# A change to a kernel

A Trainium2 kernel in raw Bass. Each change is traced through the code before it is run; then its result is given, and at the end why.

## The inputs

The reference program's inputs, by name, type and shape:

~~~text
L0_attn_x: float32 [1, 2048, 256]
L0_attn_q_a_w: float32 [682, 256]
L0_attn_q_a_ln: float32 [682]
L0_attn_q_b_w: float32 [2048, 682]
L0_attn_kv_a_w: float32 [96, 256]
L0_attn_kv_a_ln: float32 [32]
L0_attn_kv_b_w: float32 [3072, 32]
L0_attn_o_w: float32 [256, 2048]
L0_ffn_gate_w: float32 [256, 32]
L0_ffn_w_gate: float32 [32, 256, 176]
L0_ffn_w_up: float32 [32, 256, 176]
L0_ffn_w_down: float32 [32, 176, 256]
L0_ffn_sw_gate: float32 [256, 352]
L0_ffn_sw_up: float32 [256, 352]
L0_ffn_sw_down: float32 [352, 256]
L0_c: float32 [1, 256]
L0_wmod: float32 [256, 1536]
~~~

## The kernel

This version passes the check below. Parts that the changes do not touch are left out, as marked.

~~~python
from contextlib import ExitStack
import numpy as np
import concourse.bass as bass
from concourse import mybir
F32 = mybir.dt.float32
F32R = mybir.dt.float32r
F16 = mybir.dt.float16
I32 = mybir.dt.int32
U32 = mybir.dt.uint32
ALU = mybir.AluOpType
ACT = mybir.ActivationFunctionType
AX = mybir.AxisListType
ds = bass.ds
P = 128
S = 2048
D = 256
T = S // P
DK = D // P
H = 16
ROPE = 64
HALF = ROPE // 2
C = 32
# ... lines 23 to 29 stand in the diff
HC = H * C
QC = 512
E = 32
TOPK = 6
GROUPS = 4
EPG = E // GROUPS
M = 176
MH = M // 2
RW = D + 1 + TOPK
# ... lines 39 to 46 stand in the diff
C_SCALE = 16.0
CP = 64
NB = 8
class Chain:
    def __init__(self, engine, semaphore):
        self.engine, self.semaphore, self.before, self.now = engine, semaphore, 0, 0
# ... lines 53 to 58 stand in the diff
        self.before, self.now = self.start + i * each, 0
    def leave(self, end, unit=1):
        assert self.now == self.each * unit, (self.now, self.each, unit)
        self.before, self.now = self.start + end * self.each, 0
def program(nc, a, out):
    top = ExitStack()
    with top:
        def sb(stack, name, cols, dt=F32, parts=P):
            return stack.enter_context(nc.sbuf_tensor(name, [parts, cols], dt))
        x = sb(top, "x", T * D)
        ident = sb(top, "ident", P)
        ones = sb(top, "ones", P)
        mod = sb(top, "mod", 6 * D)
        wov = sb(top, "wov", 4 * D)
        cbar = sb(top, "cbar", T * HC)
        sizes = {"gate": DK * E, "lower": P, "limits": E * T, "numbers": 1, "tokens": T, "own": SLOT_TILES, "regions": E}
        routing = [sb(top, name, cols) for name, cols in sizes.items()]
        slots_dram = nc.dram_tensor("expert_rows", [E * S + 4 * P, RW], F32, kind="Internal").ap()
        ranked_dram = nc.dram_tensor("ranked_out", [SLOT_TILES * P + TOPK * S, D], F32, kind="Internal").ap()
        att = ExitStack()
        with att:
            hT = sb(att, "hT", DK * S)
# ... lines 81 to 94 stand in the diff
            return st.enter_context(nc.sbuf_tensor(name, [P, cols], dt))
        def pb(name, banks=1):
            return st.enter_context(nc.psum_tensor(name, [P, 512 * banks], F32))
# ... lines 98 to 107 stand in the diff
        lnkv = sb("lnkv", C)
        fold = sb("fold", H * KA)
# ... lines 110 to 114 left out
        hbuf = sb("hbuf", 2 * D)
        hTb = sb("hTb", 2 * D)
# ... lines 117 to 119 left out
        ckv = cbar[:, 5120:5120 + T * KA]
        junk = sb("junk", 512)
        ssq = sb("ssq", T * 3)
# ... lines 123 to 132 stand in the diff
        ld_x = sem("ld_x")
        ld_mod = sem("ld_mod")
        ld_w = sem("ld_w")
# ... lines 136 to 152 left out
        sums_ready = sem("sums_ready")
        roots_ready = sem("roots_ready")
# ... lines 155 to 160 stand in the diff
        fold_ready = sem("fold_ready")
        a_mm = sem("a_mm")
# ... lines 163 to 170 left out
        def _(sp):
            sp.sem_inc(a_mm, 2)
# ... lines 173 to 177 left out
            sp.dma_start(wqaT[:, :].rearrange("p (k n) -> p k n", k=DK),
                         a["wqaT"].rearrange("(k p) n -> p k n", p=P)).then_inc(ld_w, 16)
# ... lines 180 to 187 stand in the diff
            sp.dma_start(lnq[:, :], a["lnq"]).then_inc(ld_w, 16)
            sp.dma_start(woT, a["woT"]).then_inc(ld_w, 16)
            sp.dma_start(wv, a["wv"]).then_inc(fold_ready, 16)
            sp.wait_ge(consts, 4)
            sp.dma_start(fold[ROPE:P, :].rearrange("p (h n) -> p h n", h=H)[:, :, ROPE:KA],
                         a["wk"].rearrange("p (h n) -> p h n", h=H)).then_inc(fold_ready, 16)
            with sp.Fori(0, H // 2) as trip_no:
                h = trip_no * 2
                for u in range(2):
                    sp.wait_ge(a_mm, h + u + 1)
                    sp.dma_start(wqb[:, u * QR:(u + 1) * QR],
                                 a["wqb"][:, ds((h + u) * QR, QR)]).then_inc(ld_qb[u], 16)
        @block.gpsimd
        def _(gp):
            step = Chain(gp, pool)
            step(gp.memset(ident[:, :], 0.0))
# ... lines 204 to 217 stand in the diff
            act.activation(ccol[:, DK:2 * DK], ccol[:, 0:DK], ACT.Exp, scale=-1.0).then_inc(exp_c, 1)
            act.wait_ge(var_ready, 1)
            act.activation(rstd[:, :], tmp16[:, 0:T], ACT.Sqrt).then_inc(rstd_ready, 1)
            def keep_turned(n, u):
                act.wait_ge(ht_mm, n + 3)
                act.wait_ge(kv_mm, n + 1)
                act.copy(hTb[:, u * D:(u + 1) * D], pt[u][:, 0:D]).then_inc(ht_ready, 1)
                act.copy(hT[:, :].rearrange("p (k s) -> p k s", k=DK)[:, :, ds(n * P, P)],
                         pt[u][:, 0:D].rearrange("p (k s) -> p k s", k=DK)).then_inc(ht_ready, 1)
            def squares(n, u):
# ... lines 228 to 232 left out
                act.activation(junk[:, ds(n * C, C)], ckv[:, ds(n * KA + ROPE, C)], ACT.Square,
                               accum_out=ssq[:, ds(n * 3 + 2, 1)]).then_inc(squares_ready, 1)
# ... lines 235 to 246 left out
            with act.Fori(0, H // 2) as trip_no:
                h = trip_no * 2
                for u in range(2):
                    act.wait_ge(a_mm, h + u + 3)
                    for r in range(RT):
                        n = P if r < RT - 1 else RL
                        src = pw[u][0:n, (r // 3) * 512 + (r % 3) * KA:(r // 3) * 512 + (r % 3 + 1) * KA]
# ... lines 254 to 263 left out
        def _(v):
# ... lines 265 to 322 left out
            v.tensor_scalar(tmp16[:, 0:T], tmp16[:, 0:T], 1.0 / QR, 1e-6, ALU.mult, ALU.add).then_inc(sums_ready, 1)
            v.tensor_scalar(tmp16[:, T:2 * T], s3[:, :, 2], 1.0 / C, 1e-6, ALU.mult, ALU.add).then_inc(sums_ready, 1)
            v.wait_ge(roots_ready, 2)
            step(v.reciprocal(rq[:, :], rq[:, :]))
# ... lines 327 to 358 stand in the diff
                for j in range(4):
                    last = v.tensor_scalar(diag[g % 2][:, j * P:(j + 1) * P], ident[:, :],
                                           rq[:, 4 * g + j:4 * g + j + 1], None, ALU.mult)
                last.then_inc(diag_ready, 1)
            for g in range(2):
# ... lines 364 to 373 stand in the diff
                v.wait_ge(ov_mm, g + 1)
                v.tensor_tensor(wov[:, g * D:(g + 1) * D], pk[g % 2][:, 0:D], mod[:, 2 * D:3 * D],
                                ALU.mult).then_inc(ov_used, 1)
        @block.tensor
        def _(pe):
# ... lines 379 to 388 left out
            pe.wait_ge(ld_w, 16 * NLW)
            for s in (ht_mm, kv_mm, squares_ready, kv_ready):
                pe.sem_inc(s, 2)
            def turn(n, u):
                pe.wait_ge(h_ready, n + 1)
                for k in range(DK):
                    last = pe.transpose(pt[u][:, k * P:(k + 1) * P], hbuf[:, u * D + k * P:u * D + (k + 1) * P],
                                        ident[:, :])
                last.then_inc(ht_mm, 1)
# ... lines 398 to 419 left out
            pe.wait_ge(squares_ready, T + 2)
# ... lines 421 to 431 stand in the diff
                    pe.wait_ge(ld_qb[u], 8 * (h - u) + 16)
                    pe.wait_ge(a_used, h + 1)
                    for r in range(RT):
# ... lines 435 to 441 stand in the diff
            for n in range(3 * DK):
                c, k = n // DK, n % DK
                if n < T // 4:
                    pe.wait_ge(diag_ready, n + 1)
                    if n >= 2:
                        pe.wait_ge(rq_used, n - 1)
# ... lines 448 to 457 left out
            pe.wait_ge(k_used, T // 4 + 1)
            for g in range(4):
                if g >= 2:
                    pe.wait_ge(ov_used, g - 1)
                for j in range(4):
                    h = 4 * g + j
# ... lines 464 to 470 stand in the diff
            return st.enter_context(nc.sbuf_tensor(name, [P, cols], dt))
        def pb(name, cols=QC):
# ... lines 473 to 495 stand in the diff
        x_mm = sem("x_mm")
        x_used = sem("x_used")
        q_ready = sem("q_ready")
        max_mm = sem("max_mm")
        max_used = sem("max_used")
        neg_ready = sem("neg_ready")
        s_mm = sem("s_mm")
        p_ready = sem("p_ready")
        lo_ready = sem("lo_ready")
        o_mm = sem("o_mm")
        o_copied = sem("o_copied")
# ... lines 507 to 535 stand in the diff
            for k in range(DK):
# ... lines 537 to 540 left out
            sp.wait_ge(zeroed, 16 * (E * S // (4 * P) + 1 + DK + 6))
        @block.gpsimd
# ... lines 543 to 551 stand in the diff
                    n = h * STEPS + s
                    gp.wait_ge(p_ready, n + 3)
                    gp.wait_ge(o_mm, n + 1)
                    gp.tensor_tensor(prob_lo[s % NB][:, :], prob[s % 2][:, :], prob_hi[s % NB][:, :],
                                     ALU.subtract).then_inc(lo_ready, 1)
        @block.scalar
# ... lines 558 to 564 stand in the diff
                    act.wait_ge(s_mm, n + 1)
                    act.wait_ge(lo_ready, n + 1)
                    act.wait_ge(o_mm, n + 1)
                    act.activation(prob[s % 2][:, :], p_s[s % 2][:, :], ACT.Exp, bias=prob_scale[:, :],
# ... lines 569 to 576 stand in the diff
            with act.Fori(0, H - 1) as h:
                head(h)
            head(H - 1, more=False)
# ... lines 580 to 609 stand in the diff
            def turn(half, h, use):
                v.wait_ge(x_mm, use + 1)
                src = p_x[:, :].rearrange("p (b s n) -> p b s n", b=4, s=2)
                r = recip[:, :].rearrange("p (b s n) -> p b s n", b=4, s=2)
                step(v.reciprocal(r, src[:, :, :, C:C + 1]))
                dst = cbar[:, half * 8 * HC:(half + 1) * 8 * HC].rearrange("p (s b n) -> p b s n", s=2, b=4)
                v.tensor_tensor(dst[:, :, :, ds(h * C, C)], src[:, :, :, 0:C], r.to_broadcast([P, 4, 2, C]),
                                ALU.mult).then_inc(x_used, 1)
# ... lines 618 to 647 stand in the diff
            with v.Fori(1, H - 1) as h:
                step.before, step.now = start + (h - 1) * STEPS_V, 0
                half_head(h, 0)
                half_head(h, 1)
                assert step.now == STEPS_V
            step.before, step.now = start + (H - 2) * STEPS_V, 0
# ... lines 654 to 684 stand in the diff
                pe.wait_ge(o_copied, m + 2)
                pe.wait_ge(x_used, use + 1)
                for b in range(4):
                    last = pe.transpose(p_x[:, b * P:(b + 1) * P], att_t[:, b * P:(b + 1) * P], ident[:, :])
                last.then_inc(x_mm, 1)
# ... lines 690 to 703 stand in the diff
                if kt == 0:
                    pe.wait_ge(o_copied, m + 1)
                for part, (cc, pp) in enumerate(((c_hi, prob_hi[kt % NB]), (c_lo, prob_hi[kt % NB]),
                                                 (c_hi, prob_lo[kt % NB]))):
                    for j in range(2):
                        last = pe.matmul(p_o[j * CP:(j + 1) * CP, :], cc[:, kt * CP:(kt + 1) * CP],
                                         pp[:, j * QC:(j + 1) * QC], start=(kt == 0 and part == 0),
                                         stop=(kt == 15 and part == 2))
# ... lines 712 to 750 stand in the diff
                half_head(h, 0)
# ... lines 752 to 758 stand in the diff
        weight = outer.enter_context(nc.sbuf_tensor("weight", [P, T * 8], F32))
        mixture(nc, a, x, ident, mod, wov, cbar, routing, weight, slots_dram, ranked_dram)
        combine(nc, x, weight, ranked_dram, out)
def mixture(nc, a, x, ident, mod, wov, cbar, routing, weight, slots_dram, ranked_dram):
    st = ExitStack()
    with st:
        def sb(name, cols, dt=F32, parts=P):
            return st.enter_context(nc.sbuf_tensor(name, [parts, cols], dt))
        def pb(name):
            return st.enter_context(nc.psum_tensor(name, [P, 512], F32))
        def sem(name):
            return st.enter_context(nc.semaphore(name))
        U = 8
        UNITS = 2 * T
        PADG = 16
        PADE = E + 8
        GROUP = ((0, 2), (2, 8), (8, 16))
        gate, lower, limits, numbers, tokens, own, regions = routing
        ones = sb("ones2", P)
# ... lines 778 to 791 left out
        slot = sb("slot", T * 8, U32)
# ... lines 793 to 814 left out
        rows = [sb(f"rows{n}", RW) for n in range(U)]
# ... lines 816 to 839 left out
        x_used = sem("x_used3")
# ... lines 841 to 882 left out
        def _(sp):
# ... lines 884 to 908 left out
        def _(gp):
# ... lines 910 to 942 left out
        def _(act):
# ... lines 944 to 956 left out
            for t in range(T + 2):
# ... lines 958 to 965 left out
                for g, (first, last) in enumerate(GROUP):
                    if last + 1 == t:
                        cols = slice(first * E, last * E)
# ... lines 969 to 1033 left out
            def scores(g):
                first, last = GROUP[g]
                n = last - first
                cols = slice(first * E, last * E)
                v.wait_ge(sc_ready, g + 1)
                step(v.tensor_scalar(sc[:, cols], sc[:, cols], 1.0, None, ALU.add))
                step(v.reciprocal(sc[:, cols], sc[:, cols]))
                step(v.tensor_reduce(t3(gpad, PADG)[:, first:last, 0:GROUPS], by_group(sc[:, cols], n), AX.X, ALU.max))
# ... lines 1042 to 1224 left out
        def _(pe):
# ... lines 1226 to 1232 left out
            def project(t):
                pe.wait_ge(ct_ready, t + 1)
                if t >= 2:
                    pe.wait_ge(x_used, t - 1)
                for g in range(4):
                    last = pe.matmul(p_y[t % 2][:, 0:D], ctb[t % 2][:, g * P:(g + 1) * P], wov[:, g * D:(g + 1) * D],
                                     start=(g == 0), stop=(g == 3))
                last.then_inc(att_mm, 1)
# ... lines 1241 to 1257 left out
            def positions(g):
# ... lines 1259 to 1265 left out
                wide = lambda z, m: z.rearrange("p (t e) -> p t e", t=1).to_broadcast([P, m, E])
# ... lines 1267 to 1390 left out
def combine(nc, x, weight, ranked_dram, out):
    st = ExitStack()
    with st:
        def sb(name, cols, dt=F32):
            return st.enter_context(nc.sbuf_tensor(name, [P, cols], dt))
        def sem(name):
            return st.enter_context(nc.semaphore(name))
        B = 8
        got = [sb(f"got{n}", TOPK * D) for n in range(B)]
        loaded = [sem(f"loaded{n}") for n in range(B)]
        done = [sem(f"done5{n}") for n in range(B)]
# ... lines 1402 to 1406 left out
        def _(sp):
# ... lines 1408 to 1413 left out
        def _(act):
# ... lines 1415 to 1419 left out
        def _(v):
# ... lines 1421 to 1430 left out
def kernel(**inputs):
# ... lines 1432 to 1445 left out
    cos, sin = np.cos(angle).astype(f32), np.sin(angle).astype(f32)
# ... lines 1447 to 1454 left out
    arrays = {
# ... lines 1456 to 1463 left out
        "lnkv": np.broadcast_to(given["L0_attn_kv_a_ln"], (P, C)),
# ... lines 1465 to 1472 stand in the diff
        "own": np.arange(SLOT_TILES * P, dtype=f32).reshape(SLOT_TILES, P).T,
# ... lines 1474 to 1488 left out
~~~

## The check

Each version is built for the chip and then run in the instruction-level simulator with its race detector on. The run must end, and the outputs must be finite and agree with the reference within bounds. A version can fail by a data race, a semaphore race, a deadlock, NaN or inf, wrong values, a read of memory that it has not written, or a refusal by the build. The simulator fills memory that was never written with NaN and refuses most reads of bytes that still belong to an earlier tile.

## Change 1, to the kernel above

~~~diff
--- before.py
+++ after.py
@@ -23,7 +23,7 @@
 QK = 128
 V = 128
 KA = ROPE + C
-KS = KA + 1
+KR = C + 1
 QR = 682
 RT = -(-QR // P)
 RL = QR - (RT - 1) * P
@@ -39,8 +39,8 @@
 WIN = DK * 2 * M
 WOUT = 2 * D
 SLOT_TILES = S * TOPK // P + E
-STEPS_V = 4 * 4 + 2
-MX = 2 * T
+STEPS_V = 2 * 8
+MX = T
 SCALE = float(1.0 / np.sqrt(np.float32(QK)))
 STEPS = 32
 P_SCALE = 2.0 ** 14
@@ -53,6 +53,11 @@
     def __call__(self, instruction):
         instruction.then_inc(self.semaphore, 1)
         self.now += 1
+        self.engine.wait_ge(self.semaphore, self.before + self.now)
+    def mark(self, instruction):
+        instruction.then_inc(self.semaphore, 1)
+        self.now += 1
+    def settle(self):
         self.engine.wait_ge(self.semaphore, self.before + self.now)
     def enter(self, i, each):
         self.start, self.each = self.before + self.now, each
@@ -81,14 +86,13 @@
             weff = sb(att, "weff", DK * H * KA)
             c_hi = sb(att, "c_hi", T * CP, F16)
             c_lo = sb(att, "c_lo", T * CP, F16)
-            cosq = sb(att, "cosq", S)
-            sinq = sb(att, "sinq", S)
-            k_hi = sb(att, "k_hi", S, F32R)
-            k_lo = sb(att, "k_lo", S, F32R)
-            mods_and_weights(nc, a, x, ident, ones, mod, wov, hT, weff, c_hi, c_lo, cosq, sinq, k_hi, k_lo, cbar)
-            attention(nc, hT, weff, c_hi, c_lo, cosq, sinq, k_hi, k_lo, ident, a, routing, slots_dram, cbar)
+            cosq = sb(att, "cosq", 2 * QC)
+            sinq = sb(att, "sinq", 2 * QC)
+            keys = [sb(att, name, S, F32R) for name in ("kr_hi", "kr_lo", "kc_pair", "kc_one")]
+            mods_and_weights(nc, a, x, ident, ones, mod, wov, hT, weff, c_hi, c_lo, cosq, sinq, keys, cbar)
+            attention(nc, hT, weff, c_hi, c_lo, cosq, sinq, keys, ident, a, routing, slots_dram, cbar)
         ffn(nc, a, x, ident, mod, wov, cbar, routing, slots_dram, ranked_dram, out)
-def mods_and_weights(nc, a, x, ident, ones, mod, wov, hT, weff, c_hi, c_lo, cosq, sinq, k_hi, k_lo, cbar):
+def mods_and_weights(nc, a, x, ident, ones, mod, wov, hT, weff, c_hi, c_lo, cosq, sinq, keys, cbar):
     st = ExitStack()
     with st:
         def sb(name, cols, dt=F32):
@@ -98,10 +102,10 @@
         def sem(name):
             return st.enter_context(nc.semaphore(name))
         ccol = sb("ccol", 3 * DK)
-        caug = sb("caug", T * CP)
         cwide = sb("cwide", DK * P)
         gate_sign = sb("gate_sign", D)
         wqaT = sb("wqaT", DK * QR)
+        caug = wqaT[:, 0:T * CP]
         wqa = sb("wqa", RT * D)
         lnq = sb("lnq", RT)
         wkvT = sb("wkvT", DK * KA)
@@ -123,10 +127,11 @@
         rq = sb("rq", T)
         rc = sb("rc", T)
         tmp16 = sb("tmp16", T * 4)
-        kbuf = sb("kbuf", 4 * KA)
-        rot_a = sb("rot_a", QC)
-        rot_b = sb("rot_b", QC)
-        kraw = sb("kraw", QC)
+        kbuf = sb("kbuf", 4 * P)
+        rot_a = hbuf
+        rot_b = hTb
+        kraw = junk
+        kr_hi, kr_lo, kc_pair, kc_one = keys
         pw = [pb("pw0", 2), pb("pw1", 2)]
         pt = [pb("pt0"), pb("pt1")]
         pk = [pb("pk0"), pb("pk1")]
@@ -155,6 +160,9 @@
         k_ready = sem("k_ready")
         k_mm = sem("k_mm")
         k_used = sem("k_used")
+        kraw_ready = sem("kraw_ready")
+        hi_ready = sem("hi_ready")
+        keys_ready = sem("keys_ready")
         diag_ready = sem("diag_ready")
         rq_mm = sem("rq_mm")
         rq_used = sem("rq_used")
@@ -180,8 +188,8 @@
             sp.dma_start(wkvT[:, :].rearrange("p (k n) -> p k n", k=DK),
                          a["wkvT"].rearrange("(k p) n -> p k n", p=P)).then_inc(ld_w, 16)
             sp.dma_start(lnkv[:, :], a["lnkv"]).then_inc(ld_w, 16)
-            sp.dma_start(cosq[0:ROPE, :], a["cos"]).then_inc(ld_w, 16)
-            sp.dma_start(sinq[0:ROPE, :], a["sin"]).then_inc(ld_w, 16)
+            sp.dma_start(cosq[:, :], a["cos"]).then_inc(ld_w, 16)
+            sp.dma_start(sinq[:, :], a["sin"]).then_inc(ld_w, 16)
             sp.dma_start(wqa[:, 0:(RT - 1) * D].rearrange("p (k n) -> p k n", n=D),
                          a["wqa"][0:(RT - 1) * P, :].rearrange("(k p) n -> p k n", p=P)).then_inc(ld_w, 16)
             sp.dma_start(wqa[0:RL, (RT - 1) * D:RT * D], a["wqa"][(RT - 1) * P:QR, :]).then_inc(ld_w, 16)
@@ -204,14 +212,29 @@
             step(gp.affine_select(out=ident[:, :], in_=ident[:, :], compare_op=ALU.not_equal, fill=1.0,
                                   base=0, pattern=[[-1, P]], channel_multiplier=1))
             step(gp.memset(ones[:, :], 1.0))
-            step(gp.memset(k_hi[KA:KS, :].bitcast(F32), 1.0))
-            step(gp.memset(k_lo[KA:KS, :].bitcast(F32), 0.0))
+            for c in range(2):
+                step(gp.memset(kc_one[c * ROPE + C:c * ROPE + KR, :].bitcast(F32), 1.0))
             step(gp.memset(fold[:, :], 0.0))
-            step(gp.memset(caug[:, :], 0.0))
-            step(gp.memset(caug[:, :].rearrange("p (t n) -> p t n", t=T)[:, :, C:C + 1], 1.0))
             step(gp.tensor_copy(fold[0:ROPE, :].rearrange("p (h n) -> p h n", h=H)[:, :, 0:ROPE],
                                 ident[0:ROPE, 0:ROPE].rearrange("p (h n) -> p h n", h=1).to_broadcast([ROPE, H, ROPE])))
             gp.sem_inc(consts, 4)
+            for q in range(T // 4):
+                base, rest = q % 2 * ROPE, (1 - q % 2) * ROPE
+                cols = slice(q * QC, (q + 1) * QC)
+                turned, kept = slice(base, base + ROPE), slice(rest, rest + C)
+                gp.wait_ge(kraw_ready, q + 1)
+                for part in (turned, slice(rest, rest + ROPE)):
+                    gp.tensor_copy(kr_hi[part, cols], kraw[turned, :]).then_inc(hi_ready, 1)
+                for b in range(2):
+                    for tile in (kc_one, kc_pair):
+                        gp.tensor_copy(tile[b * ROPE:b * ROPE + C, cols], kraw[kept, :]).then_inc(hi_ready, 1)
+                gp.wait_ge(hi_ready, 6 * q + 6)
+                for part in (turned, slice(rest, rest + ROPE)):
+                    step(gp.tensor_tensor(kr_lo[part, cols], kraw[turned, :], kr_hi[turned, cols].bitcast(F32), ALU.subtract))
+                for b in range(2):
+                    step(gp.tensor_tensor(kc_pair[b * ROPE + C:b * ROPE + 2 * C, cols], kraw[kept, :],
+                                          kc_one[kept, cols].bitcast(F32), ALU.subtract))
+                gp.sem_inc(keys_ready, 1)
         @block.scalar
         def _(act):
             act.wait_ge(ld_mod, 32)
@@ -327,32 +350,38 @@
             step(v.reciprocal(rc[:, :], rc[:, :]))
             v.wait_ge(ld_w, 16 * NLW)
             v.wait_ge(kv_ready, T + 2)
-            with v.Fori(0, T // 4) as q:
-                step.enter(q, 6)
+            step(v.memset(kbuf[:, :], 0.0))
+            step(v.memset(caug, 0.0))
+            step(v.memset(caug.rearrange("p (t n) -> p t n", t=T)[:, :, C:C + 1], 1.0))
+            for q in range(T // 4):
+                base, rest = q % 2 * ROPE, (1 - q % 2) * ROPE
+                tok = slice(q // 2 * QC, (q // 2 + 1) * QC)
+                turned = slice(base, base + ROPE)
                 for j in range(4):
                     t = q * 4 + j
                     if j == 0:
                         v.wait_ge(k_used, q + 1)
-                    v.tensor_copy(kbuf[:, j * KA:j * KA + ROPE], ckv[:, ds(t * KA, ROPE)]).then_inc(k_ready, 1)
-                    v.scalar_tensor_tensor(out=kbuf[:, j * KA + ROPE:(j + 1) * KA], in0=ckv[:, ds(t * KA + ROPE, C)],
-                                           scalar=rc[:, ds(t, 1)], in1=lnkv[:, :], op0=ALU.mult,
-                                           op1=ALU.mult).then_inc(k_ready, 1)
-                    v.scalar_tensor_tensor(out=caug[:, ds(t * CP, C)], in0=ckv[:, ds(t * KA + ROPE, C)],
-                                           scalar=rc[:, ds(t, 1)], in1=lnkv[:, :], op0=ALU.mult,
-                                           op1=ALU.mult).then_inc(k_ready, 1)
+                    kb = kbuf[:, j * P:(j + 1) * P]
+                    latent = ckv[:, t * KA + ROPE:(t + 1) * KA]
+                    at_rope, at_rest = base, rest
+                    v.tensor_copy(kb[:, at_rope:at_rope + ROPE], ckv[:, t * KA:t * KA + ROPE]).then_inc(k_ready, 1)
+                    v.scalar_tensor_tensor(out=kb[:, at_rest:at_rest + C], in0=latent, scalar=rc[:, t:t + 1], in1=lnkv[:, :],
+                                           op0=ALU.mult, op1=ALU.mult).then_inc(k_ready, 1)
+                    v.scalar_tensor_tensor(out=caug[:, t * CP:t * CP + C], in0=latent, scalar=rc[:, t:t + 1], in1=lnkv[:, :],
+                                           op0=ALU.mult, op1=ALU.mult).then_inc(k_ready, 1)
                 v.wait_ge(k_mm, q + 1)
-                step(v.tensor_tensor(rot_a[0:ROPE, :], pk[0][0:ROPE, :], cosq[0:ROPE, ds(q * QC, QC)], ALU.mult))
-                step(v.tensor_tensor(rot_b[HALF:ROPE, :], pk[0][0:HALF, :], sinq[0:HALF, ds(q * QC, QC)], ALU.mult))
-                step(v.tensor_tensor(rot_b[0:HALF, :], pk[0][HALF:ROPE, :], sinq[HALF:ROPE, ds(q * QC, QC)], ALU.mult))
-                step(v.tensor_tensor(kraw[0:ROPE, :], rot_a[0:ROPE, :], rot_b[0:ROPE, :], ALU.add))
-                step(v.tensor_copy(kraw[ROPE:KA, :], pk[0][ROPE:KA, :]))
-                step(v.tensor_copy(k_hi[0:KA, ds(q * QC, QC)], kraw[0:KA, :]))
-                v.tensor_tensor(k_lo[0:KA, ds(q * QC, QC)], kraw[0:KA, :],
-                                k_hi[0:KA, ds(q * QC, QC)].bitcast(F32), ALU.subtract).then_inc(k_used, 1)
+                step.mark(v.tensor_tensor(rot_a[turned, :], pk[0][turned, :], cosq[turned, tok], ALU.mult))
+                for dst, from_ in ((base + HALF, base), (base, base + HALF)):
+                    step.mark(v.tensor_tensor(rot_b[dst:dst + HALF, :], pk[0][from_:from_ + HALF, :],
+                                              sinq[from_:from_ + HALF, tok], ALU.mult))
+                if q:
+                    v.wait_ge(keys_ready, q)
+                v.tensor_copy(kraw[rest:rest + C, :], pk[0][rest:rest + C, :]).then_inc(k_used, 1)
                 v.wait_ge(k_used, q + 2)
-            step.leave(T // 4)
-            step(v.tensor_scalar(c_hi[:, :], caug[:, :], C_SCALE, None, ALU.mult))
-            v.scalar_tensor_tensor(out=c_lo[:, :], in0=caug[:, :], scalar=C_SCALE, in1=c_hi[:, :], op0=ALU.mult,
+                step.settle()
+                v.tensor_tensor(kraw[turned, :], rot_a[turned, :], rot_b[turned, :], ALU.add).then_inc(kraw_ready, 1)
+            step(v.tensor_scalar(c_hi[:, :], caug, C_SCALE, None, ALU.mult))
+            v.scalar_tensor_tensor(out=c_lo[:, :], in0=caug, scalar=C_SCALE, in1=c_hi[:, :], op0=ALU.mult,
                                    op1=ALU.subtract)
             diag = (rot_a, rot_b)
             def spread(g):
@@ -364,10 +393,10 @@
                 spread(g)
             for g in range(T // 4):
                 v.wait_ge(rq_mm, g + 1)
-                tok = slice(g * QC, (g + 1) * QC)
-                v.tensor_tensor(cosq[0:ROPE, tok], cosq[0:ROPE, tok], pt[g % 2][0:ROPE, :], ALU.mult)
-                v.tensor_tensor(sinq[0:ROPE, tok], sinq[0:ROPE, tok], pt[g % 2][0:ROPE, :], ALU.mult)
-                v.tensor_copy(cosq[ROPE:KA, tok], pt[g % 2][ROPE:KA, :]).then_inc(rq_used, 1)
+                for k in range(DK):
+                    tok = hT[:, k * S + g * QC:k * S + (g + 1) * QC]
+                    last = v.tensor_tensor(tok, tok, pt[g % 2][:, :], ALU.mult)
+                last.then_inc(rq_used, 1)
                 if g + 2 < T // 4:
                     spread(g + 2)
             for g in range(4):
@@ -421,11 +450,11 @@
             pe.sem_inc(k_used, 1)
             pe.sem_inc(a_used, 2)
             pe.wait_ge(fold_ready, 32)
-            with pe.Fori(0, T // 4) as q:
+            for q in range(T // 4):
                 pe.wait_ge(k_ready, 12 * q + 12)
                 pe.wait_ge(k_used, q + 1)
                 for j in range(4):
-                    last = pe.transpose(pk[0][0:KA, j * P:(j + 1) * P], kbuf[:, j * KA:(j + 1) * KA], ident[:, :])
+                    last = pe.transpose(pk[0][:, j * P:(j + 1) * P], kbuf[:, j * P:(j + 1) * P], ident[:, :])
                 last.then_inc(k_mm, 1)
                 for j in range(4):
                     h, u = q * 4 + j, j % 2
@@ -435,7 +464,7 @@
                         n = P if r < RT - 1 else RL
                         last = pe.matmul(pw[u][0:n, (r // 3) * 512 + (r % 3) * KA:(r // 3) * 512 + (r % 3 + 1) * KA],
                                          wqb[:, u * QR + r * P:u * QR + r * P + n],
-                                         fold[:, ds(h * KA, KA)], start=(r % 3 == 0), stop=True,
+                                         fold[:, h * KA:(h + 1) * KA], start=(r % 3 == 0), stop=True,
                                          skip_group_check=True)
                     last.then_inc(a_mm, 1)
             pe.wait_ge(a_used, H + 2)
@@ -464,7 +493,7 @@
                     last = pe.matmul(pk[g % 2][C * j:C * (j + 1), 0:D], wv[:, h * C:(h + 1) * C],
                                      woT[:, h * D:(h + 1) * D], start=True, stop=True)
                 last.then_inc(ov_mm, 1)
-def attention(nc, hT, weff, c_hi, c_lo, cosq, sinq, k_hi, k_lo, ident, a, routing, slots_dram, cbar):
+def attention(nc, hT, weff, c_hi, c_lo, cosq, sinq, keys, ident, a, routing, slots_dram, cbar):
     st = ExitStack()
     with st:
         def sb(name, cols, dt=F32):
@@ -473,23 +502,25 @@
             return st.enter_context(nc.psum_tensor(name, [P, cols], F32))
         def sem(name):
             return st.enter_context(nc.semaphore(name))
-        q_hi = [sb("q_hi0", 2 * QC, F32R), sb("q_hi1", 2 * QC, F32R)]
-        q_lo = [sb("q_lo0", 2 * QC, F32R), sb("q_lo1", 2 * QC, F32R)]
-        wq = sb("wq", DK * KA)
+        kr_hi, kr_lo, kc_pair, kc_one = keys
+        qr_hi, qr_lo, qc_hi, qc_lo = ([sb(f"{name}{u}", QC, F32R) for u in range(2)]
+                                      for name in ("qr_hi", "qr_lo", "qc_hi", "qc_lo"))
+        wq = sb("wq", DK * P)
         prob = [sb(f"prob{n}", 2 * QC) for n in range(2)]
         prob_hi = [sb(f"prob_hi{n}", 2 * QC, F16) for n in range(NB)]
         prob_lo = [sb(f"prob_lo{n}", 2 * QC, F16) for n in range(NB)]
         prob_scale = sb("prob_scale", 1)
         identr = sb("identr", P, F32R)
-        q_raw = sb("q_raw", QC)
+        qr_raw = sb("qr_raw", QC)
+        qc_raw = sb("qc_raw", QC)
         rot = sb("rot", QC)
-        maxes = sb("maxes", MX)
-        maxneg = sb("maxneg", T // 2, F32R)
+        maxes = sb("maxes", 2 * MX)
+        maxneg = sb("maxneg", 4 * KR, F32R)
         att_t = sb("att_t", QC)
         recip = sb("recip", 8)
         zeros = sb("zeros", 4 * RW)
         p_s = [pb("p_s0", 2 * QC), pb("p_s1", 2 * QC)]
-        p_m = [pb("p_m0"), pb("p_m1")]
+        p_m = pb("p_m", 2 * QC)
         p_o = pb("p_o")
         p_x = pb("p_x")
         wq_ready = sem("wq_ready")
@@ -507,29 +538,26 @@
         zero_rows = sem("zero_rows")
         zeroed = sem("zeroed")
         vec = sem("vec")
-        def plan(g, first=False, more=True, after=True):
-            at = [[] for _ in range(12)]
-            begin, end, done = {0: (2, 11, 0), 1: (1, 12, 9), 2: (0, 12, 20), 3: (0, 0, 32)}[g]
+        PARTS = ((kr_hi, qr_hi, ROPE), (kr_hi, qr_lo, ROPE), (kr_lo, qr_hi, ROPE), (kc_pair, qc_hi, 2 * C),
+                 (kc_one, qc_lo, KR))
+        SLOTS = 4 * len(PARTS)
+        def plan(g, first=False, more=True):
+            at = [[] for _ in range(SLOTS)]
             if more:
-                for slot in range(begin, end):
-                    at[slot].append(("max", done + slot - begin))
+                for i, slot in enumerate(((1, 5, 9, 13, 17), (1, 4, 7, 11, 14, 17), (1, 5, 9, 13, 17), ())[g]):
+                    at[slot].append(("max", (0, 5, 11, 16)[g] + i))
             if g == 0 and not first:
-                at[2].append(("turn", 0))
-            if g == 0 and more:
-                at[11].append(("project", 1))
+                at[9].append(("turn", None))
             if g == 3 and more:
-                at[1].append(("row", 0))
-                at[3].append(("row", 1))
-            if g == 3 and after:
-                at[5].append(("project", 0))
+                at[7].append(("rows", None))
             return at
         def x_use(m, what):
-            return 5 * m + 4 + [("turn", 0), ("project", 1), ("row", 0), ("row", 1), ("project", 0)].index(what)
+            return 4 * m + 4 + ("turn", "rope", "rest", "rows").index(what)
         block = st.enter_context(nc.Block())
         @block.sync
         def _(sp):
             rows = slots_dram.rearrange("(n p r) d -> n p (r d)", p=P, r=4)
-            sp.wait_ge(zero_rows, 4)
+            sp.wait_ge(zero_rows, 3)
             with sp.Fori(0, E * S // (4 * P) + 1) as n:
                 sp.dma_start(rows[ds(n, 1), :, :].rearrange("a p n -> (a p) n"), zeros[:, :]).then_inc(zeroed, 16)
             gate, lower, limits, numbers, tokens, own, regions = routing
@@ -543,9 +571,8 @@
         def _(gp):
             gp.memset(prob_scale[:, :], float(np.log(P_SCALE))).then_inc(zero_rows, 1)
             gp.wait_ge(zero_rows, 1)
-            for u in range(2):
-                gp.memset(q_lo[u][KA:KS, :].bitcast(F32), 0.0).then_inc(zero_rows, 1)
-                gp.wait_ge(zero_rows, u + 2)
+            gp.memset(maxneg[:, :].bitcast(F32), 0.0).then_inc(zero_rows, 1)
+            gp.wait_ge(zero_rows, 2)
             gp.memset(zeros[:, :], 0.0).then_inc(zero_rows, 1)
             with gp.Fori(0, H) as h:
                 for s in range(STEPS):
@@ -558,7 +585,11 @@
         def _(act):
             w3 = weff[:, :].rearrange("p (k n) -> p k n", k=DK)
             def copy_wq(h):
-                act.copy(wq[:, :].rearrange("p (k n) -> p k n", k=DK), w3[:, :, ds(h * KA, KA)]).then_inc(wq_ready, 1)
+                wide = wq[:, :].rearrange("p (k n) -> p k n", k=DK)
+                act.copy(wide[:, :, 0:ROPE], w3[:, :, ds(h * KA, ROPE)]).then_inc(wq_ready, 1)
+                for n in range(2):
+                    act.copy(wide[:, :, ROPE + n * C:ROPE + (n + 1) * C],
+                             w3[:, :, ds(h * KA + ROPE, C)]).then_inc(wq_ready, 1)
             def head(h, more=True):
                 for s in range(STEPS):
                     n = h * STEPS + s
@@ -569,8 +600,8 @@
                                    scale=SCALE)
                     act.activation(prob_hi[s % NB][:, :], p_s[s % 2][:, :], ACT.Exp, bias=prob_scale[:, :],
                                    scale=SCALE).then_inc(p_ready, 1)
-                    if s == 9 and more:
-                        act.wait_ge(x_mm, x_use(2 * h, ("project", 1)) + 1)
+                    if s == 3 and more:
+                        act.wait_ge(x_mm, x_use(2 * h, "turn") + 1)
                         copy_wq(h + 1)
             act.preload_act_table(ACT.Exp)
             copy_wq(0)
@@ -580,30 +611,46 @@
         @block.vector
         def _(v):
             step = Chain(v, vec)
-            def project(m, c, half, use):
-                tok = slice((2 * half + c) * QC, (2 * half + c + 1) * QC)
-                q = slice(c * QC, (c + 1) * QC)
+            def project_rope(m, half, use):
+                tok = slice(half * QC, (half + 1) * QC)
                 v.wait_ge(x_mm, use + 1)
-                v.wait_ge(q_ready, 2 * m + c + 1)
-                step(v.tensor_tensor(q_raw[0:KA, :], p_x[0:KA, :], cosq[0:KA, tok], ALU.mult))
-                step(v.tensor_tensor(rot[HALF:ROPE, :], p_x[0:HALF, :], sinq[0:HALF, tok], ALU.mult))
-                v.tensor_tensor(rot[0:HALF, :], p_x[HALF:ROPE, :], sinq[HALF:ROPE, tok], ALU.mult).then_inc(x_used, 1)
+                step.mark(v.tensor_tensor(qr_raw[:, :], p_x[:, :], cosq[:, tok], ALU.mult))
+                for n, (dst, src) in enumerate(((HALF, 0), (0, HALF), (ROPE + HALF, ROPE), (ROPE, ROPE + HALF))):
+                    turned = v.tensor_tensor(rot[dst:dst + HALF, :], p_x[src:src + HALF, :], sinq[src:src + HALF, tok], ALU.mult)
+                    if n < 3:
+                        step.mark(turned)
+                turned.then_inc(x_used, 1)
                 v.wait_ge(x_used, use + 2)
-                step(v.tensor_tensor(q_raw[0:ROPE, :], q_raw[0:ROPE, :], rot[0:ROPE, :], ALU.add))
-                step(v.tensor_copy(q_hi[half][0:KA, q], q_raw[0:KA, :]))
-                v.tensor_tensor(q_lo[half][0:KA, q], q_raw[0:KA, :], q_hi[half][0:KA, q].bitcast(F32),
+                step.settle()
+                step(v.tensor_tensor(qr_raw[:, :], qr_raw[:, :], rot[:, :], ALU.add))
+            def project_rest(m, use):
+                v.wait_ge(x_mm, use + 1)
+                v.tensor_copy(qc_raw[:, :], p_x[:, :]).then_inc(x_used, 1)
+                v.wait_ge(x_used, use + 2)
+            def split(m, half, first=False):
+                if not first:
+                    v.wait_ge(s_mm, 16 * m - 16)
+                step(v.tensor_copy(qr_hi[half][:, :], qr_raw[:, :]))
+                v.tensor_copy(qc_hi[half][:, :], qc_raw[:, :]).then_inc(q_ready, 1)
+                step(v.tensor_tensor(qr_lo[half][:, :], qr_raw[:, :], qr_hi[half][:, :].bitcast(F32), ALU.subtract))
+                v.wait_ge(q_ready, 2 * m + 1)
+                v.tensor_tensor(qc_lo[half][:, :], qc_raw[:, :], qc_hi[half][:, :].bitcast(F32),
                                 ALU.subtract).then_inc(q_ready, 1)
+            by_tile = maxes[:, :].rearrange("p (j c k) -> p j c k", j=4, c=2)
             def maximum(n, m):
                 v.wait_ge(max_mm, MX * m + n + 1)
-                v.tensor_reduce(maxes[:, n:n + 1], p_m[n % 2][:, :], AX.X, ALU.max).then_inc(max_used, 1)
+                v.tensor_reduce(by_tile[:, n // 4, :, n % 4], p_m[:, :].rearrange("p (c n) -> p c n", c=2), AX.X,
+                                ALU.max).then_inc(max_used, 1)
                 if n == MX - 1:
-                    v.wait_ge(max_used, MX * m + MX + 2)
-                    v.tensor_reduce(maxneg[:, :], maxes[:, :].rearrange("p (t c) -> p t c", c=4), AX.X, ALU.max,
+                    v.wait_ge(max_used, MX * m + MX + 1)
+                    v.tensor_reduce(maxneg[:, :].rearrange("p (j z) -> p j z", j=4)[:, :, 0:KR:C], by_tile, AX.X, ALU.max,
                                     negate=True).then_inc(neg_ready, 1)
                     v.wait_ge(neg_ready, m + 1)
-            def row(c, half, use):
+            def rows(m, half, use):
                 v.wait_ge(x_mm, use + 1)
-                v.tensor_copy(q_hi[half][KA:KS, c * QC:(c + 1) * QC], p_x[0:1, :]).then_inc(x_used, 1)
+                v.wait_ge(q_ready, 2 * m + 2)
+                v.tensor_copy(qc_lo[half][C:C + 1, :], p_x[0:1, :])
+                v.tensor_copy(qc_lo[half][ROPE + C:ROPE + C + 1, :], p_x[C:C + 1, :]).then_inc(x_used, 1)
             def copy_out(m):
                 v.wait_ge(o_mm, 16 * m + 16 + NB)
                 v.tensor_copy(att_t[:, :], p_o[:, :]).then_inc(o_copied, 1)
@@ -618,30 +665,34 @@
                 v.wait_ge(x_used, use + 2)
             def half_head(h, half, first=False, more=True, after=True):
                 m = 2 * h + half
+                missing = 0 if after else 2
                 for g in range(4):
                     if g == 0 and not first:
                         copy_out(m - 1)
-                    for todo in plan(g, first, more, after):
-                        for what in todo:
-                            kind, c = what
-                            if kind == "max":
-                                maximum(c, m + 1)
-                            elif kind == "turn":
-                                turn(1 - half, h - (1 - half), x_use(m, what) - (0 if more else 1))
-                            elif kind == "row":
-                                row(c, 1 - half, x_use(m, what))
-                            elif c == 1:
-                                project(m + 1, 1, 1 - half, x_use(m, what))
+                    for todo in plan(g, first, more):
+                        for what, n in todo:
+                            if what == "max":
+                                maximum(n, m + 1)
+                            elif what == "turn":
+                                turn(1 - half, h - (1 - half), x_use(m, what) - (0 if more else missing))
                             else:
-                                project(m + 2, 0, half, x_use(m, what))
+                                rows(m + 1, 1 - half, x_use(m, what) - missing)
+                    if g == 1 and after:
+                        project_rope(m + 2, half, x_use(m, "rope"))
+                    if g == 2 and after:
+                        project_rest(m + 2, x_use(m, "rest"))
+                if after:
+                    split(m + 2, half)
             step(v.tensor_copy(identr[:, :], ident[:, :]))
-            for c in range(2):
-                project(0, c, 0, c)
+            project_rope(0, 0, 0)
+            project_rest(0, 1)
+            split(0, 0, first=True)
             for n in range(MX):
                 maximum(n, 0)
-            for c in range(2):
-                row(c, 0, 2 + c)
-            project(1, 0, 1, 4)
+            rows(0, 0, 2)
+            project_rope(1, 1, 3)
+            project_rest(1, 4)
+            split(1, 1, first=True)
             half_head(0, 0, first=True)
             half_head(0, 1)
             start = step.now
@@ -654,31 +705,44 @@
             half_head(H - 1, 0, after=False)
             half_head(H - 1, 1, more=False, after=False)
             copy_out(2 * H - 1)
-            turn(1, H - 1, 5 * 2 * H - 1)
+            turn(1, H - 1, x_use(2 * H, "turn") - 5)
         @block.tensor
         def _(pe):
-            for s, n in ((x_used, 1), (q_ready, 1), (max_used, 2), (p_ready, 2), (lo_ready, 2), (o_mm, NB), (o_copied, 1)):
+            for s, n in ((x_used, 1), (max_used, 1), (p_ready, 2), (lo_ready, 2), (o_mm, NB), (o_copied, 1)):
                 pe.sem_inc(s, n)
-            def project(c, h, half, use):
-                pe.wait_ge(wq_ready, h + 1)
+            def project_rope(h, half, use):
+                pe.wait_ge(wq_ready, 3 * h + 3)
                 pe.wait_ge(x_used, use + 1)
-                c += 2 * half
                 for k in range(DK):
-                    last = pe.matmul(p_x[0:KA, :], wq[:, k * KA:(k + 1) * KA],
-                                     hT[:, k * S + c * QC:k * S + (c + 1) * QC], start=(k == 0), stop=(k == DK - 1))
+                    for c in range(2):
+                        last = pe.matmul(p_x[c * ROPE:(c + 1) * ROPE, :], wq[:, k * P:k * P + ROPE],
+                                         hT[:, k * S + (2 * half + c) * QC:k * S + (2 * half + c + 1) * QC],
+                                         start=(k == 0), stop=(k == DK - 1))
+                last.then_inc(x_mm, 1)
+            def project_rest(half, use):
+                pe.wait_ge(x_used, use + 1)
+                for k in range(DK):
+                    for c in range(2):
+                        last = pe.matmul(p_x[c * ROPE:(c + 1) * ROPE, :], wq[:, k * P + ROPE:(k + 1) * P],
+                                         hT[:, k * S + (2 * half + c) * QC:k * S + (2 * half + c + 1) * QC],
+                                         start=(k == 0), stop=(k == DK - 1))
                 last.then_inc(x_mm, 1)
             def maximum(n, m, half):
                 j, kc = n // 4, n % 4
-                if kc == 0:
-                    pe.wait_ge(q_ready, 2 * m + j // 4 + 2)
+                if n == 0:
+                    pe.wait_ge(q_ready, 2 * m + 1)
                 pe.wait_ge(max_used, MX * m + n + 1)
-                pe.matmul(p_m[n % 2][:, :], q_hi[half][0:KA, j * P:(j + 1) * P], k_hi[0:KA, kc * QC:(kc + 1) * QC],
-                          start=True, stop=True).then_inc(max_mm, 1)
-            def row(c, m, use):
+                for part, (kk, qq) in enumerate(((kr_hi, qr_hi), (kc_pair, qc_hi))):
+                    for c in range(2):
+                        b = slice(c * ROPE, (c + 1) * ROPE)
+                        last = pe.matmul(p_m[:, c * QC:(c + 1) * QC], qq[half][b, j * P:(j + 1) * P],
+                                         kk[b, kc * QC:(kc + 1) * QC], start=(part == 0), stop=(part == 1))
+                last.then_inc(max_mm, 1)
+            def rows(m, use):
                 pe.wait_ge(neg_ready, m + 1)
                 pe.wait_ge(x_used, use + 1)
                 for j in range(4):
-                    last = pe.matmul(p_x[0:1, j * P:(j + 1) * P], maxneg[:, 4 * c + j:4 * c + j + 1], identr[:, :],
+                    last = pe.matmul(p_x[0:KR, j * P:(j + 1) * P], maxneg[:, j * KR:(j + 1) * KR], identr[:, :],
                                      start=True, stop=True)
                 last.then_inc(x_mm, 1)
             def turn(m, use):
@@ -690,14 +754,16 @@
             def scores(part, kt, m, half, rows_use):
                 if part == 0:
                     if kt == 0:
-                        pe.wait_ge(x_used, rows_use + 2)
+                        pe.wait_ge(q_ready, 2 * m + 2)
                     pe.wait_ge(p_ready, 16 * m + kt + 1)
-                keys = slice(kt * P, (kt + 1) * P)
-                kk, qq = ((k_hi, q_hi), (k_hi, q_lo), (k_lo, q_hi))[part]
-                for j in range(2):
-                    last = pe.matmul(p_s[kt % 2][:, j * QC:(j + 1) * QC], kk[0:KS, keys],
-                                     qq[half][0:KS, j * QC:(j + 1) * QC], start=(part == 0), stop=(part == 2))
-                if part == 2:
+                if part == len(PARTS) - 1 and kt == 0:
+                    pe.wait_ge(x_used, rows_use + 2)
+                kk, qq, n = PARTS[part]
+                for c in range(2):
+                    b = slice(c * ROPE, c * ROPE + n)
+                    last = pe.matmul(p_s[kt % 2][:, c * QC:(c + 1) * QC], kk[b, kt * P:(kt + 1) * P], qq[half][b, :],
+                                     start=(part == 0), stop=(part == len(PARTS) - 1))
+                if part == len(PARTS) - 1:
                     last.then_inc(s_mm, 1)
             def weigh(kt, m):
                 pe.wait_ge(lo_ready, 16 * m + kt + 3)
@@ -712,39 +778,39 @@
                 last.then_inc(o_mm, 1)
             def half_head(h, half, first=False, more=True, after=True):
                 m = 2 * h + half
+                missing = 0 if after else 2
                 for g in range(4):
-                    at = plan(g, first, more, after)
-                    for slot in range(12):
-                        kt, part = 4 * g + 2 + slot // 3, slot % 3
+                    at = plan(g, first, more)
+                    for slot in range(SLOTS):
+                        kt, part = 4 * g + 2 + slot // len(PARTS), slot % len(PARTS)
                         if kt < 16:
                             scores(part, kt, m, half, None)
                         elif more:
-                            scores(part, kt - 16, m + 1, 1 - half, x_use(m, ("row", 1)))
-                        for what in at[slot]:
-                            kind, c = what
-                            if kind == "max":
-                                maximum(c, m + 1, 1 - half)
-                            elif kind == "turn":
-                                turn(m - 1, x_use(m, what) - (0 if more else 1))
-                            elif kind == "row":
-                                row(c, m + 1, x_use(m, what))
-                            elif c == 1:
-                                project(1, h + half, 1 - half, x_use(m, what))
+                            scores(part, kt - 16, m + 1, 1 - half, x_use(m, "rows") - missing)
+                        for what, n in at[slot]:
+                            if what == "max":
+                                maximum(n, m + 1, 1 - half)
+                            elif what == "turn":
+                                turn(m - 1, x_use(m, what) - (0 if more else missing))
                             else:
-                                project(0, h + 1, half, x_use(m, what))
+                                rows(m + 1, x_use(m, what) - missing)
+                    if g == 1 and after:
+                        project_rope(h + 1, half, x_use(m, "rope"))
+                    if g == 2 and after:
+                        project_rest(half, x_use(m, "rest"))
                     for kt in range(4 * g, 4 * g + 4):
                         weigh(kt, m)
-            pe.wait_ge(zero_rows, 3)
-            for c in range(2):
-                project(c, 0, 0, c)
+            pe.wait_ge(zero_rows, 2)
+            project_rope(0, 0, 0)
+            project_rest(0, 1)
             for n in range(MX):
                 maximum(n, 0, 0)
-            for c in range(2):
-                row(c, 0, 2 + c)
+            rows(0, 2)
             for kt in range(2):
-                for part in range(3):
-                    scores(part, kt, 0, 0, 3)
-            project(0, 0, 1, 4)
+                for part in range(len(PARTS)):
+                    scores(part, kt, 0, 0, 2)
+            project_rope(0, 1, 3)
+            project_rest(1, 4)
             half_head(0, 0, first=True)
             half_head(0, 1)
             with nc.Fori(1, H - 1, engines=[pe.engine], hint_back_edge=True) as h:
@@ -752,7 +818,7 @@
                 half_head(h, 1)
             half_head(H - 1, 0, after=False)
             half_head(H - 1, 1, more=False, after=False)
-            turn(2 * H - 1, 5 * 2 * H - 1)
+            turn(2 * H - 1, x_use(2 * H, "turn") - 5)
 def ffn(nc, a, x, ident, mod, wov, cbar, routing, slots_dram, ranked_dram, out):
     outer = ExitStack()
     with outer:
@@ -1465,8 +1531,8 @@
         "wk": kvb[:, :QK - ROPE].transpose(1, 0, 2).reshape(QK - ROPE, H * C),
         "wv": kvb[:, QK - ROPE:].transpose(1, 0, 2).reshape(V, H * C),
         "woT": given["L0_attn_o_w"].T.reshape(H, V, D).transpose(1, 0, 2).reshape(V, H * D),
-        "cos": np.concatenate([cos, cos]),
-        "sin": np.concatenate([sin, -sin]),
+        "cos": np.concatenate([cos, cos]).reshape(ROPE, 2, 2, QC).transpose(2, 0, 1, 3).reshape(P, 2 * QC),
+        "sin": np.concatenate([sin, -sin]).reshape(ROPE, 2, 2, QC).transpose(2, 0, 1, 3).reshape(P, 2 * QC),
         "gate": given["L0_ffn_gate_w"],
         "experts": np.concatenate([w_in, w_out], axis=2),
         "lower": np.triu(np.ones((P, P), f32), 1),
~~~

### Trace

1. Hunks in order.
- Constants: `KS`→`KR = 33`; `STEPS_V = 16`; `MX = 16`.
- `Chain` gains `mark` and `settle`.
- Buffers: `cosq`/`sinq` become 1024 columns on 128 partitions; four `keys` tiles appear; `caug` aliases `wqaT`; `rot_a`, `rot_b`, `kraw` alias `hbuf`, `hTb`, `junk`; `kbuf` is 4*128.
- Semaphores `kraw_ready`, `hi_ready`, `keys_ready` are added.
- GpSimd now splits the keys; Vector's key loop is unrolled, and `rq` now scales `hT`.
- PE's key loop is unrolled with 128-row transposes.
- Attention: new q tiles, a two-bank `p_m`, `maxneg` 4*33, a new plan, `x_use` with four uses per half, five score parts, `split`, `rows`.
- Host: cos/sin relaid.

2. Is the host layout consistent? Axes (64, half, c, 512) transposed to (c, 64, half, 512) put token block 2*half+c at partitions c*64 and columns half*512. The key loop reads `base = q % 2 * ROPE` and `tok = q // 2`; queries use `half`, with hT block `2 * half + c`. They agree.

3. Aliases. Could `caug` zeros hit `wqaT` while PE reads it, or `kraw` hit `junk` while Scalar writes it? Vector has already formed `sums_ready` from `ssq`, and waits `kv_ready >= T + 2` and `ld_w`; the squares follow the PE products. The loops that do this are left out, but the values Vector has already consumed come after those reads. `hbuf` and `hTb` have 512 columns, which equals QC.

4. Key loop, q=0: base 0, rest 64. `kbuf` columns 0:64 hold rope, 64:96 latent, 96:128 zero. PE waits `k_ready >= 12`, transposes into all of `pk[0]`, and `k_mm` becomes 1. Vector marks three products, copies `kraw[64:96]` (`k_used` 1→2), settles, and adds into `kraw[0:64]`. At q=1, columns 64:128 are rope and 0:32 latent; 32:64 hold old finite values, which the transposes carry into rows 32:64 of `pk[0]` that no later line reads. PE's second transposes need `k_ready >= 24`, issued after `settle`, so reads of `pk[0]` are over. At q=3 the final `k_used` is 5, matching `T // 4 + 1`.

5. GpSimd: `kraw_ready >= q + 1` covers the add; the copy was already waited through `k_used`. Six copies give `hi_ready` 6q+6. The subtractions read `kr_hi[turned]` and `kc_one[kept]`, both written in these six. Is `kraw` rewritten early? Vector waits `keys_ready >= q` before the next copy, and the increment follows four waited steps. GpSimd copies between different start partitions (0 to 64). The Trainium skill describes core k as owning 16 partitions and warns that consecutive Pool instructions are no barrier between cores; the `hi_ready` wait supplies it. No rule there refuses the shift, but this stays a residual risk. Start partitions 32 and 96 carry at most 32 rows, and paired inputs start together.

6. `rot_a` at q+1 is rewritten after the add at q: Vector first waits `k_mm`, which needs `k_ready` increments issued after that add. This closes the write-after-read.

7. `hT` scaling reads all 128 rows of `pt`. Before, only rows below 96 were read. The producing matmul lies in left-out lines 448 to 457; its row count cannot be seen. `ones` is 128 columns wide, so a full output is plausible but unproved. Scaling hT by the token factor commutes with the projection. One operand is PSUM, one SBUF: legal.

8. Space in attention, by columns: 15985 top, 18432 att (hT 4096, weff 3072, c 1024, cos/sin 2048, keys 8192), then q 4096, wq 256, prob 2048, hi/lo 8192, and 1+128+1024+512+32+132+512+8+1052. The total is 52410*4 = 209640 bytes against about 208 KiB: about 3,200 left, room for small padding. The earlier phase shrinks by 384 columns net. PSUM: 4+2+1+1 = 8 banks.

9. `p_x` uses. The preamble takes 0 rope, 1 rest, 2 rows, 3 rope, 4 rest. Half m=0 takes 5, 6, 7; m=1 takes 8 to 11. At m=2H-2, turn is 4m+4 and rows is 4m+5; at m=2H-1, turn is 4m+2, which is next; the last is 8H-1 after 8H-2. `x_used` starts at 1 and gains one per use, so every `use + 1` and `use + 2` is met.

10. Steps per half: turn 1, rope 4 marks plus 1 step, split 2, making 8; two halves make 16 = `STEPS_V`.

11. Maxima: slots give 5+6+5 = 16. With `max_used` starting at 1, n=1 of m=0 needs 2, given by Vector's n=0. After n=15 the wait is 16m+17. `0:KR:C` picks columns 0 and 32; the rest of `maxneg` is zeroed, and PE waits `zero_rows >= 2` before the first maximum, so Vector's writes follow the memset.

12. q buffers: `split(m + 2)` waits `s_mm >= 16 * (m + 2) - 16`, all scores of half m. PE's maximum waits `q_ready >= 2m+1`: `qr_hi` was stepped and `qc_hi` carries the increment. Scores wait 2m+2 and part 4 waits `rows_use + 2`. `rows` writes row 32 and 96 after `q_ready >= 2m+2`, so split cannot overwrite them later.

13. Does a deadlock arise at `s == 3`? Scalar waits for turn 8h+5 on `x_mm`. PE issues turn at slot 9 straight after the scores of kt 3, and needs only exponentials of earlier tiles. All reads of the old `wq` ended at use 8h+2. For h=0 the wait is 5, given by use 4. Project_rope then gets `wq_ready >= 3h+6` at the end of group 1. Vector's order of maxima, turn, rope, rest and rows matches PE's.

14. PE legality: block c contracts at partitions c*64 into bank c, so row tiles never share a bank, as the Trainium skill's PSUM page demands. Projection groups at column halves lie in different quadrants, so their clears do not meet. `kc_pair` times doubled latent gives hi and lo parts; `kc_one` with 33 rows adds the row. All rows read are written.

15. Nothing fails in the printed lines. The riskiest new access is `qr_hi[half]` overwritten by `split`, closed by `v.wait_ge(s_mm, 16 * m - 16)`. Open risks are the hidden `pt` producer and the GpSimd partition shift. A pass is the forecast.

Verdict before the run: it passes the check (chance of passing: 75 in 100).

### Result

The version passed the check. It also gave the right result on a Trainium2 chip.

## Why change 1 passed

A near version failed with a data race:

~~~text
RaceCondition: Serialization hazard (Pool instruction with Q7 core 2 writing SBUF partitions 32-47 then Pool instruction with Q7 core 0 writing SBUF partitions 32-47): the earlier instruction is Pool instruction #19 and engine Pool is only synchronized with Pool instructions through #18 when the current instruction issues; two Q7 cores both reading, or both writing, the same 16 SBUF partitions at the same time can corrupt data and hang the Pool engine (seen on trn2 hardware). Make the Pool engine wait for the earlier instruction's completion before it issues the current one.
Earlier instruction:
[cut]
~~~

From that version to this one:

~~~diff
--- before.py
+++ after.py
@@ -231,9 +231,9 @@
                 gp.wait_ge(hi_ready, 6 * q + 6)
                 for part in (turned, slice(rest, rest + ROPE)):
-                    gp.tensor_tensor(kr_lo[part, cols], kraw[turned, :], kr_hi[turned, cols].bitcast(F32),
-                                     ALU.subtract).then_inc(keys_ready, 1)
+                    step(gp.tensor_tensor(kr_lo[part, cols], kraw[turned, :], kr_hi[turned, cols].bitcast(F32), ALU.subtract))
                 for b in range(2):
-                    gp.tensor_tensor(kc_pair[b * ROPE + C:b * ROPE + 2 * C, cols], kraw[kept, :],
-                                     kc_one[kept, cols].bitcast(F32), ALU.subtract).then_inc(keys_ready, 1)
+                    step(gp.tensor_tensor(kc_pair[b * ROPE + C:b * ROPE + 2 * C, cols], kraw[kept, :],
+                                          kc_one[kept, cols].bitcast(F32), ALU.subtract))
+                gp.sem_inc(keys_ready, 1)
         @block.scalar
         def _(act):
@@ -376,5 +376,5 @@
                                               sinq[from_:from_ + HALF, tok], ALU.mult))
                 if q:
-                    v.wait_ge(keys_ready, 4 * q)
+                    v.wait_ge(keys_ready, q)
                 v.tensor_copy(kraw[rest:rest + C, :], pk[0][rest:rest + C, :]).then_inc(k_used, 1)
                 v.wait_ge(k_used, q + 2)
@@ -660,5 +660,5 @@
                 r = recip[:, :].rearrange("p (b s n) -> p b s n", b=4, s=2)
                 step(v.reciprocal(r, src[:, :, :, C:C + 1]))
-                dst = cbar[:, half * 8 * HC:(half + 1) * 8 * HC].rearrange("p (s b n) -> p s b n", s=2, b=4)
+                dst = cbar[:, half * 8 * HC:(half + 1) * 8 * HC].rearrange("p (s b n) -> p b s n", s=2, b=4)
                 v.tensor_tensor(dst[:, :, :, ds(h * C, C)], src[:, :, :, 0:C], r.to_broadcast([P, 4, 2, C]),
                                 ALU.mult).then_inc(x_used, 1)
~~~

The riskiest place is the run of four GpSimd subtractions in each trip. At q=0 `kr_lo[part, cols]` starts at partition 0 and then 64; `kc_pair[b * ROPE + C:...]` starts at 32 and then 96. In a Pool compute instruction the Q7 cores count from the operand's start partition, so core 2 writes partitions 32-47 of `kr_lo[0:64]`, while core 0 writes 32-47 of `kc_pair[32:64]`. These are different tiles, but the message gives the rule: two cores on the same 16 partitions must not both be writing. The skill pages add that consecutive Pool instructions are no barrier between cores.

The near version put only `.then_inc(keys_ready, 1)` on these four, with no Pool wait between them. Its message, core 2 then core 0 on 32-47, fits that pair alone among the printed Pool instructions: only `kc_pair[32:64]` puts core 0 on 32-47 with an unwaited Pool write, `kr_lo[0:64]`, before it. This version wraps each in `step(...)`, which waits on Pool's own semaphore, and raises `keys_ready` once per trip, so Vector's wait becomes `q`.

The six unwaited copies stay safe: every operand starts at 0 or 64 with at most 64 rows, so each 16-partition group keeps one core. `hi_ready >= 6 * q + 6` then closes them before the subtractions.

The trace in hindsight. Step 5 came nearest: it saw the Pool core warning and the "four waited steps". But it used those waits only to protect `kraw`, and took the core hazard as one of reading through the `hi_ready` wait. It never compared which cores write partitions 32-47 from starts 0 and 32, nor why the six unwaited copies are safe.

Step 13 is false in "needs only exponentials of earlier tiles": PE's `turn` also waits `o_copied, m + 2` and `x_used, use + 1`, both from Vector. Nor does it come "straight after" the scores of kt 3: slot 9 of group 0 holds a maximum first, which waits `max_used`.

The sums in steps 8 to 12 recount correctly. Steps 3 and 7 rested on left-out lines. The pass, with the right chip result, settles the `pt` rows, the `wqaT` alias and the GpSimd partition shift for these inputs.

To carry over. When a change adds back-to-back GpSimd compute instructions on partition slices, map each operand's cores from its own start partition. Require a Pool completion wait or an explicit Pool drain between two such instructions wherever two different cores would both write, or both read, the same 16 partitions, even in different tiles.
